# A change to a kernel

A Trainium2 kernel in raw Bass. Each change is traced through the code before it is run; then its result is given, and at the end why.

## The inputs

From the reference program:

~~~python
kernel_name = 'mk_prb_d1_jaxref_r4_2d4126'
~~~

The reference program's inputs, by name, type and shape:

~~~text
L0_attn_x: float32 [8, 512, 256]
L0_attn_W_q: float32 [256, 256]
L0_attn_b_q: float32 [256]
L0_attn_W_k: float32 [256, 256]
L0_attn_b_k: float32 [256]
L0_attn_W_v: float32 [256, 256]
L0_attn_b_v: float32 [256]
L0_attn_W_o: float32 [256, 256]
L0_attn_b_o: float32 [256]
L0_attn_rel_k_table: float32 [5, 16]
L0_attn_rel_v_table: float32 [5, 16]
L0_ffn_W_r: float32 [256, 256]
L0_ffn_W_k: float32 [256, 256]
L0_ffn_W_v: float32 [256, 256]
L0_ffn_mu_r: float32 [256]
L0_ffn_mu_k: float32 [256]
~~~

## The kernel

This version passes the check below. Parts that the changes do not touch are left out, as marked.

~~~python
from contextlib import ExitStack
import concourse.bass as bass
from concourse import mybir
F32 = mybir.dt.float32
F16 = mybir.dt.float16
ALU = mybir.AluOpType
ACT = mybir.ActivationFunctionType
P = 128
HEADS, HD = 16, 16
CH = 2
GROUP = 4
STEPS = 8
SLOTS = 8
LEAD = 3
SCALE = 0.25
M_UNIT = 64.0
MASKED = -1e30
EPS = 1e-5
ROOT_GUESS = 0x5F3759DF
NEWTON = 3
KEY_AT = [768, 0, 512, 384]
HEAD_COLS = 1280
FILLS = [
# ... lines 24 to 29 left out
FILL_SLOT = {0: 0, 1: 1, 3: 2, 4: 3, 6: 4}
MAX_BANK = [n % 3 for n in range(STEPS * SLOTS - 1)] + [1]
JOBS = [
    ("xf", 0, 1, 0, 0, [0]),
    ("xf", 1, 1, 1, 1, [3]),
    ("heads", 2, -1, 0, 0, [4]),
    ("ffn_v", 1, 0, 0, 1, [5, 6, 7, 8]),
    ("q", 0, 1, 0, 0, [9, 11]),
    ("m", 1, 0, 0, 1, [11]),
    ("k", 0, 1, 0, 1, [13, 15]),
    ("q", 1, 1, 1, 0, [16, 19]),
    ("heads", 3, -1, 1, 1, [20]),
    ("k", 1, 1, 1, 0, [21, 23]),
    ("m", 2, 0, 1, 1, [25]),
    ("v", 0, 1, 0, 1, [28, 29, 30, 30]),
    ("pairs", 0, 1, 0, 0, [29]),
# ... lines 46 to 50 left out
    ("o", 1, -1, 1, 1, [40, 41, 42, 43]),
    ("m", 3, 0, 2, 0, [41]),
    ("v", 1, 1, 1, 0, [43, 44, 45, 45]),
    ("ffn_k", 0, 1, 0, 1, [46, 47]),
    ("heads", 1, 0, 3, 0, [50]),
    ("ffn_k", 1, 1, 1, 1, [51, 53]),
    ("gate", 0, 1, 0, 0, [52, 54, 55, 56]),
    ("m", 0, 1, 3, 1, [58]),
    ("ffn_v", 0, 1, 1, 0, [58, 59, 60, 61]),
    ("gate", 1, 1, 1, 1, [61, 62, 63, 63]),
]
BANK_OF = {(what, which): bank for what, which, _, _, bank, _ in JOBS}
class Batch:
    def __init__(self, offset, register=None):
        self.offset, self.register = offset, register
    def __add__(self, n):
        return Batch(self.offset + n, self.register)
    def __sub__(self, n):
        return self + -n
    @property
    def parity(self):
        return self.offset % 2
    def real(self, batches):
        return self.register is not None or 0 <= self.offset < batches
    def is_first(self, offset):
        return self.register is None and self.offset == offset
    def index(self):
        return self.offset if self.register is None else self.register * 2 + self.offset
class Count:
    def __init__(self, sem, n, first, unit=1):
        self.sem, self.n, self.first, self.unit = sem, n, first, unit
    def after(self, it, pos):
        fixed = (self.n * (it.offset - self.first[0]) + pos - self.first[1] + 1) * self.unit
        if it.register is None:
            return self.sem, max(fixed, 0)
        assert fixed > 0, "an event before the first, in the loop"
        return self.sem, it.register * (2 * self.n * self.unit) + fixed
    def happened(self, it, pos):
        return it.register is not None or (it.offset, pos) >= self.first
def rwkv_attention_block(nc, x, W_q, b_q, W_k, b_k, W_v, b_v, W_o, b_o, rel_k, rel_v, W_r, W_fk, W_fv,
                         mu_r, mu_k, out):
    BATCHES, SEQ, E = x.shape
    TB = SEQ // P
    NG = HEADS // GROUP
# ... lines 95 to 97 left out
    with ExitStack() as ctx:
        def sb(name, shape, dt=F32):
            return ctx.enter_context(nc.sbuf_tensor(name, shape, dt))
        def sem(name):
            return ctx.enter_context(nc.semaphore(name))
        w_q, w_k, w_v, w_o = (sb(f"w_{n}", [P, CH, E]) for n in "qkvo")
        w_rT, w_fkT, w_fvT = (sb(n, [P, CH, E]) for n in ("w_rT", "w_fkT", "w_fvT"))
        rel_row = sb("rel_row", [1, 3, HD])
        cols = sb("cols", [P, 6, CH])
        rel_v_all = sb("rel_v_all", [P, 3, HD])
# ... lines 108 to 116 left out
        stats = sb("stats", [P, TB, 6])
        mean_var = sb("mean_var", [P, TB, 2])
        rstd, var_eps, root_a, root_b, neg_mean = (sb(n, [P, TB]) for n in ("rstd", "var_eps", "root_a", "root_b", "neg_mean"))
        xn = sb("xn", [P, TB, E])
        xf = sb("xf", [P, CH, SEQ + 1])
        dx = sb("dx", [P, CH, SEQ])
        xr = sb("xr", [P, CH, SEQ])
        xk = dx
        qf = sb("qf", [P, CH, SEQ])
        kf = sb("kf", [P, CH, SEQ])
        qh, ql, kh, kl = (sb(n, [P, CH, SEQ], F16) for n in ("qh", "ql", "kh", "kl"))
        band_prod = sb("band_prod", [P, 2, CH, SEQ])
        pair_rows = sb("pair_rows", [P, SEQ])
        band = [sb(f"band{i}", [P, TB, 2, HEADS]) for i in range(2)]
        v0 = [sb(f"v0_{i}", [P, TB, HEADS, 2 * HD]) for i in range(2)]
        v_own = [sb(f"v_own{i}", [P, TB, E]) for i in range(2)]
        v_prev = [sb(f"v_prev{i}", [P, TB, E]) for i in range(2)]
        v_next = sb("v_next", [P, TB, E])
        ffn_act = sb("ffn_act", [P, CH, SEQ])
        gate = sb("gate", [P, TB, E])
        q_stack = [sb(f"q_stack{g}", [P, GROUP, SEQ], F16) for g in range(NG)]
        k_stack = [sb(f"k_stack{g}", [P, GROUP, SEQ], F16) for g in range(NG)]
        probs = [sb(f"probs{i}", [P, GROUP, HEAD_COLS]) for i in range(2)]
        staging = probs[1][:, :, :].rearrange("p h n -> p (h n)")
        rows = staging[0:1, 0:6 * E].rearrange("p (r n) -> p r n", n=E)
        b_k_row = staging[0:1, 6 * E:7 * E]
        mu_rows = staging[0:1, 7 * E:9 * E].rearrange("p (r n) -> p r n", n=E)
        b_v_all = staging[:, 9 * E:10 * E]
        spill = [sb(f"spill{i}", [P, SEQ], F16) for i in range(3)]
        mx = [sb(f"mx{g}", [P, GROUP, TB]) for g in range(NG)]
        beside = sb("beside", [P, TB, HEADS])
        m16 = [sb(f"m16_{g}", [P, GROUP, TB], F16) for g in range(NG)]
# ... lines 149 to 157 left out
        inv = sb("inv", [P, TB, GROUP])
        num = sb("num", [P, TB, GROUP, HD])
        y = sb("y", [P, TB, E])
        yT = sb("yT", [P, CH, SEQ])
        split_q = [nc.dram_tensor(f"split_q{c}", (2 * P, SEQ), F16, kind="Internal").ap() for c in range(CH)]
        split_k = [nc.dram_tensor(f"split_k{c}", (2 * P, SEQ), F16, kind="Internal").ap() for c in range(CH)]
        bank = [ctx.enter_context(nc.psum_tensor(f"bank{i}", [P, 512], F32)) for i in range(8)]
        max_bank, fill_bank, o_bank, spare = bank[0:3], bank[3:5], bank[5], bank[6:8]
        weights_in = [sem(f"w_{n}_in") for n in ("q", "k", "v", "o", "ffn")]
        rows_in = sem("rows_in")
        consts_ready, vconsts_ready, turned_weights, cols_made = (
            sem(n) for n in ("consts_ready", "vconsts_ready", "turned_weights", "cols_made"))
        weights_taken, cols_taken, rows_ready, zeros_ready = (
            sem(n) for n in ("weights_taken", "cols_taken", "rows_ready", "zeros_ready"))
        pool_waited, dve_waited, sp_waited = sem("pool_waited"), sem("dve_waited"), sem("sp_waited")
        def count(name, n, first, unit=1):
            return Count(sem(name), n, first, unit)
        x_loaded = count("x_loaded", 1, (-2, 0), 16)
# ... lines 176 to 179 left out
        xn_turned = count("xn_turned", 2, (-1, 0))
        xf_stored = count("xf_stored", 2, (-1, 0))
        q_made = count("q_made", 2, (-1, 0))
        q_taken = count("q_taken", 2, (-1, 0))
        q_low = count("q_low", 2, (-1, 0))
        k_made = count("k_made", 2, (-1, 0))
# ... lines 186 to 190 left out
        pairs_summed = count("pairs_summed", 1, (-1, 0))
        pairs_taken = count("pairs_taken", 1, (-1, 0))
        band_turned = count("band_turned", 1, (-1, 0))
        band_taken = count("band_taken", 1, (-1, 0))
        v_made = count("v_made", 2, (-1, 0))
        v_stored = count("v_stored", 2, (-1, 0))
        v_shifted = count("v_shifted", 3, (-1, 0), 16)
        dx_made = count("dx_made", 2, (-1, 0))
        mixed = count("mixed", 4, (-1, 0))
        ffn_k_made = count("ffn_k_made", 2, (-1, 0))
        relu_made = count("relu_made", 2, (-1, 0))
        ffn_k_taken = count("ffn_k_taken", 2, (-1, 0))
# ... lines 203 to 231 left out
        o_made = count("o_made", 2, (1, 0))
# ... lines 233 to 236 left out
        def spare_free(job, it):
            n, at, bank = job - 1, it, JOBS[job][4]
            while True:
                if n < 0:
                    n, at = n + len(JOBS), at - 1
                what, _, ahead, pos, b, _ = JOBS[n]
                if b == bank and (at.offset < -1 or (at + ahead).real(BATCHES)):
                    return last_read[what].after(at, pos)
                n -= 1
        def iterations(eng, body):
            for b in (-2, -1, 0):
                body(Batch(b))
            with eng.Fori(0, 3) as i:
                body(Batch(1, i))
                body(Batch(2, i))
            for b in (7, 8):
                body(Batch(b))
        def has_ln(it):
            return it.register is not None or it.offset <= 6
        def max_target(it, s):
            return (it, s + LEAD) if s + LEAD < STEPS else (it + 1, s + LEAD - STEPS)
        def max_back(n):
            back = 1
            while MAX_BANK[n - back] != MAX_BANK[n]:
                back += 1
            return back
        SETTLE = {1: (0, 1), 3: (0, 2), 5: (0, 3), 7: (1, 0)}
        TAIL = {0: (-1, 2), 2: (-1, 3), 4: (0, 0), 6: (0, 1)}
        TAKE = (5, 21, 38, 51)
        BAND = {1: (-1, 3), 3: (0, 0), 5: (0, 1), 7: (0, 2)}
        block = ctx.enter_context(nc.Block())
        @block.sync
        def _(sp):
            def load_weights():
                for n, (src, dst) in enumerate(((W_q, w_q), (W_k, w_k), (W_v, w_v), (W_o, w_o))):
                    sp.dma_start(dst[:, :, :], src.rearrange("(c p) n -> p c n", p=P)).then_inc(weights_in[n], 16)
                for n, src in enumerate((W_r, W_fk, W_fv)):
                    sp.dma_start(probs[0][:, n, 0:CH * E].rearrange("p (c n) -> p c n", c=CH),
                                 src.rearrange("(c p) n -> p c n", p=P)).then_inc(weights_in[4], 16)
# ... lines 276 to 291 left out
            def store_split(it, c):
                for n, (src, dst, half, ready) in enumerate((
                        (qh, split_q, 0, q_taken), (ql, split_q, 1, q_low),
                        (kh, split_k, 0, k_high), (kl, split_k, 1, k_low))):
                    if n == 0 and (it.register is not None or it.offset >= 0):
                        for g in (2 * c, 2 * c + 1):
                            sp.wait_ge(*stack_loaded[g].after(it if g == 3 else it - 1, 5))
                            sp.sem_inc(sp_waited, 1)
                    sp.wait_ge(*ready.after(it, c))
                    sp.dma_start(dst[c].rearrange("(h l e) t -> h l e t", l=2, e=HD)[:, half, :, :],
                                 src[:, c, :]).then_inc(split_stored[c].sem, 16)
# ... lines 303 to 345 left out
        def _(pool):
# ... lines 347 to 370 left out
            def split_q_low(it, c):
                pool.wait_ge(*q_taken.after(it, c))
                pool.wait_ge(*split_stored[c].after(it - 1, 3))
                nc.gpsimd.tensor_tensor(ql[:, c, :], qf[:, c, :], qh[:, c, :], ALU.subtract).then_inc(q_low.sem, 1)
            def split_k_low(it, c):
                pool.wait_ge(*k_high.after(it, c))
                pool.wait_ge(*split_stored[c].after(it - 1, 3))
                nc.gpsimd.tensor_tensor(kl[:, c, :], kf[:, c, :], kh[:, c, :], ALU.subtract).then_inc(k_low.sem, 1)
            def body(it):
                nxt = it + 1
                for s in range(STEPS):
                    if s == 0 and it.real(BATCHES):
                        pool.wait_ge(*gate_taken.after(it - 1, 1))
                        pool.sem_inc(pool_waited, 1)
                        g2 = gate[:, 2:4, :]
                        nc.gpsimd.tensor_scalar(g2, g2, 0.5, 0.5, ALU.mult, ALU.add).then_inc(gate_ready.sem, 1)
                    if s == 0 and nxt.real(BATCHES):
                        for c in range(CH):
                            pool.wait_ge(*xf_stored.after(it, c))
                            if c == 0:
                                pool.wait_ge(*ffn_k_made.after(it - 1, 1))
                            nc.gpsimd.tensor_tensor(dx[:, c, :], xf[:, c, 0:SEQ], xf[:, c, 1:SEQ + 1],
                                                    ALU.subtract).then_inc(dx_made.sem, 1)
# ... lines 394 to 416 left out
                                                    channel_multiplier=-1).then_inc(probs_masked.sem, 1)
                    if s == 1 and nxt.real(BATCHES):
                        split_q_low(it, 0)
                    if s in BAND and (it + BAND[s][0]).real(BATCHES):
                        at, g = it + BAND[s][0], BAND[s][1]
                        pos = g + 1
                        e_own = band_exp[g][:, 0].rearrange("p h t -> p t h")
# ... lines 424 to 455 left out
        def _(act):
# ... lines 457 to 462 left out
            act.dma_start(b_v_all[:, :], b_v.rearrange("(o n) -> o n", o=1).to_broadcast([P, E])).then_inc(rows_in, 16)
            act.dma_start(b_o_all[:, :], b_o.rearrange("(o n) -> o n", o=1).to_broadcast([P, E])).then_inc(rows_in, 16)
            def take_weights():
                for n, dst in enumerate((w_rT, w_fkT, w_fvT)):
                    act.wait_ge(turned_weights, n + 1)
                    nc.scalar.activation(dst[:, :, :], bank[3 + n][:, :].rearrange("p (c n) -> p c n", c=CH),
                                         ACT.Copy).then_inc(weights_taken, 1)
            def take_cols():
                act.wait_ge(cols_made, 1)
                nc.scalar.activation(cols[:, :, :], o_bank[:, 0:12].rearrange("p (a c) -> p a c", c=CH),
                                     ACT.Copy).then_inc(cols_taken, 1)
                act.wait_ge(cols_taken, 1)
            def take_gate(it, j):
                act.wait_ge(*gate_made.after(it, j))
                act.wait_ge(*ffn_added.after(it if j else it - 1, 1 - j))
                nc.scalar.activation(gate[:, 2 * j:2 * j + 2, :],
                                     spare[BANK_OF["gate", j]][:, :].rearrange("p (t n) -> p t n", t=2),
                                     ACT.Tanh, scale=0.5).then_inc(gate_taken.sem, 1)
            def body(it):
                nxt, late = it + 1, it - 1
                for s in range(STEPS):
                    for k in range(SLOTS):
# ... lines 485 to 494 left out
                        if n in (1, 4) and nxt.real(BATCHES):
                            c = n // 4
                            act.wait_ge(*xn_turned.after(it, c))
                            act.wait_ge(*mixed.after(late, 3))
                            nc.scalar.activation(xf[:, c, 1:SEQ + 1], spare[BANK_OF["xf", c]][:, :],
                                                 ACT.Copy).then_inc(xf_stored.sem, 1)
                        if s in SETTLE and n == {1: 12, 3: 26, 5: 42, 7: 59}[s] and (it + SETTLE[s][0]).real(BATCHES):
                            at, g = it + SETTLE[s][0], SETTLE[s][1]
                            act.wait_ge(*m_turned.after(at, g - 1))
                            before = (at, g - 1) if g else (at - 1, 3)
# ... lines 505 to 527 left out
                                                 bias=cols[:, 1, c:c + 1]).then_inc(k_high.sem, 1)
                        if n == 30 and nxt.real(BATCHES):
                            act.wait_ge(*pairs_summed.after(it, 0))
                            act.wait_ge(*band_turned.after(late, 0))
                            nc.scalar.activation(pair_rows[:, :], spare[BANK_OF["pairs", 0]][:, :],
                                                 ACT.Copy).then_inc(pairs_taken.sem, 1)
                        if n == 32 and nxt.real(BATCHES):
                            act.wait_ge(*band_turned.after(it, 0))
# ... lines 536 to 545 left out
                        if n in (34, 36) and late.real(BATCHES):
                            c = (n - 34) // 2
                            act.wait_ge(*y_turned.after(it, c))
                            nc.scalar.activation(yT[:, c, :], spare[BANK_OF["yT", c]][:, :],
                                                 ACT.Copy).then_inc(yT_stored.sem, 1)
                        if n in (48, 54) and nxt.real(BATCHES):
                            c = (n - 48) // 6
                            act.wait_ge(*ffn_k_made.after(it, c))
                            act.wait_ge(*ffn_k_taken.after(late, c))
                            nc.scalar.activation(ffn_act[:, c, :], spare[BANK_OF["ffn_k", c]][:, :],
                                                 ACT.Relu).then_inc(relu_made.sem, 1)
                        if n in range(43, 48) and has_ln(it):
                            if n < 43 + TB:
                                t = n - 43
                                if t == 0:
                                    act.wait_ge(*ln_step.after(it, 1))
                                    act.wait_ge(*xn_turned.after(it, 1))
                                nc.scalar.activation(xn[:, t, :], x_nat[it.parity][:, t, :], ACT.Identity,
                                                     bias=neg_mean[:, t:t + 1]).then_inc(centred.sem, 1)
                            if n > 43:
                                t = n - 44
                                act.wait_ge(*centred.after(it, t))
                                last = nc.scalar.activation(xn[:, t, :], xn[:, t, :], ACT.Copy, scale=rstd[:, t:t + 1])
                                if t == TB - 1:
# ... lines 570 to 590 left out
        def _(dve):
            def start_setup():
                dve.wait_ge(rows_in, 8 * 16)
                per_head = "p (h d) -> p h d"
                first_rel = rel_row[:, 0, :].unsqueeze(1).to_broadcast([1, HEADS, HD])
                nc.vector.tensor_tensor(rows[0:1, 1, :].rearrange(per_head, d=HD),
                                        b_k_row[:, :].rearrange(per_head, d=HD), first_rel, ALU.add)
                for n, r in ((2, 2), (3, 1)):
                    nc.vector.tensor_tensor(rows[0:1, n, :].rearrange(per_head, d=HD),
                                            rel_row[:, r, :].unsqueeze(1).to_broadcast([1, HEADS, HD]), first_rel,
                                            ALU.subtract)
                nc.vector.tensor_scalar(rows[0:1, 4:6, :], mu_rows[:, :, :], -1.0, 1.0, ALU.mult,
                                        ALU.add).then_inc(rows_ready, 1)
                for r in range(3):
                    nc.vector.tensor_tensor(v_bias[:, r, :].rearrange(per_head, d=HD),
                                            b_v_all[:, :].rearrange(per_head, d=HD),
                                            rel_v_all[:, r, :].unsqueeze(1).to_broadcast([P, HEADS, HD]),
                                            ALU.add).then_inc(vconsts_ready, 1)
            def finish_setup():
                dve.wait_ge(vconsts_ready, 3)
                dve.wait_ge(consts_ready, 15)
                dve.wait_ge(cols_taken, 1)
# ... lines 613 to 652 left out
            def settle_max(it, s):
                at, g = it + SETTLE[s][0], SETTLE[s][1]
                apart = beside[:, :, GROUP * g:GROUP * (g + 1)].rearrange("p t h -> p h t")
                dve.wait_ge(*max_taken.after(at, 8 * (2 * g + 1 - LEAD) + 7))
                if g == 0:
                    dve.wait_ge(*beside_made.after(at - 1, 2))
                nc.vector.scalar_tensor_tensor(m16[g][:, :, :], mx[g][:, :, :], -1.0 / M_UNIT, apart,
                                               ALU.mult, ALU.min).then_inc(m_rounded.sem, 1)
            def prepare_band(it, n):
                scores = band[(it + 1).parity]
                if n == 0:
                    dve.wait_ge(*band_taken.after(it, 0))
                    made = nc.vector.memset(scores[0:1, 0, 1, :], MASKED)
                elif n == 1:
                    dve.wait_ge(*beside_made.after(it, 0))
                    made = nc.vector.tensor_tensor(beside[:, :, :], scores[:, :, 0, :], scores[:, :, 1, :], ALU.max)
                else:
                    dve.wait_ge(*beside_made.after(it, 1))
                    made = nc.vector.tensor_scalar(beside[:, :, :], beside[:, :, :], -1.0 / M_UNIT, None, ALU.mult)
                made.then_inc(beside_made.sem, 1)
            def shift_band(it, s):
                at, g = it + SETTLE[s][0], SETTLE[s][1]
                pair = band[at.parity][:, :, :, GROUP * g:GROUP * (g + 1)]
                dve.wait_ge(*m_rounded.after(at, g - 1))
                dve.wait_ge(*band_exped.after(at - 1, g - 1))
                for n in range(2):
                    last = nc.vector.scalar_tensor_tensor(band_arg[g][:, n], m16[g][:, :, :], M_UNIT,
                                                          pair[:, :, n, :].rearrange("p t h -> p h t"),
                                                          ALU.mult, ALU.add)
                last.then_inc(band_shifted.sem, 1)
            def body(it):
                nxt, late = it + 1, it - 1
                for s in range(STEPS):
                    for k in range(SLOTS):
                        n = SLOTS * s + k
                        if it.is_first(-1):
                            if n == 0:
                                start_setup()
                            if n == 10:
                                finish_setup()
                            if n in (15, 16, 20, 24):
                                g = (15, 16, 20, 24).index(n)
# ... lines 695 to 706 left out
                        if n in (18, 19, 26, 27) and nxt.real(BATCHES):
                            c, part = (n - 18) // 8, (n - 18) % 8
                            if part == 0:
                                dve.wait_ge(*k_high.after(it, c))
                                dve.wait_ge(*q_taken.after(it, c))
                                dve.wait_ge(*pairs_summed.after(late, 0))
                                nc.vector.scalar_tensor_tensor(band_prod[:, 0, c, :], kf[:, c, :], cols[:, 2, c:c + 1],
                                                               qf[:, c, :], ALU.add, ALU.mult)
                            else:
                                nc.vector.scalar_tensor_tensor(band_prod[:, 1, c, 1:SEQ], kf[:, c, 0:SEQ - 1],
                                                               cols[:, 3, c:c + 1], qf[:, c, 1:SEQ],
                                                               ALU.add, ALU.mult).then_inc(k_taken.sem, 1)
                        if n in (11, 12, 13, 14) and nxt.real(BATCHES):
                            c = (n - 11) % 2
                            dst, row = (xr, 4) if n < 13 else (xk, 5)
                            dve.wait_ge(*dx_made.after(it, c))
                            if n >= 13:
                                dve.wait_ge(*mixed.after(it, c))
                            nc.vector.scalar_tensor_tensor(dst[:, c, :], dx[:, c, :], cols[:, row, c:c + 1],
                                                           xf[:, c, 1:SEQ + 1], ALU.mult,
                                                           ALU.add).then_inc(mixed.sem, 1)
                        if n in (31, 32, 33, 46, 47, 48) and nxt.real(BATCHES):
                            j, r = (n - 31) // 15, (n - 31) % 15
                            src = spare[BANK_OF["v", j]][:, :].rearrange("p (t h d) -> p t h d", t=2, h=HEADS)
                            if r == 0:
                                dve.wait_ge(*v_made.after(it, j))
                            if n == 31:
                                dve.wait_ge(*v_shifted.after(late, 2))
                                dve.wait_ge(*band_values.after(it, 0))
                            ts = slice(2 * j, 2 * j + 2)
                            dst = (v0[nxt.parity][:, ts, :, 0:HD],
# ... lines 738 to 754 left out
                            nc.vector.scalar_tensor_tensor(ffn_act[:, c, :], spare[BANK_OF["ffn_k", c]][:, :], 0.0,
                                                           ffn_act[:, c, :], ALU.max, ALU.mult).then_inc(ffn_k_taken.sem, 1)
# ... lines 757 to 775 left out
                        if at.real(BATCHES):
                            g, i, qb = pair // 2, 2 * (pair % 2) + k // 4, TB - 1 - k % 4
                            width = P * (qb + 1)
                            dve.wait_ge(*max_scored.after(it, 8 * s + k))
                            dve.sem_inc(dve_waited, 1)
                            nc.vector.tensor_tensor_reduce(out=spill[MAX_BANK[n]][:, 0:width], in0=max_bank[MAX_BANK[n]][:, 0:width],
                                                           in1=key_mask[:, SEQ - width:SEQ], scale=1.0,
                                                           scalar=MASKED, op0=ALU.add, op1=ALU.max,
                                                           accum_out=mx[g][:, i, qb:qb + 1]).then_inc(max_taken.sem, 1)
# ... lines 785 to 787 left out
        def _(pe):
            def turn_weights():
                pe.wait_ge(weights_in[4], 3 * 16)
                pe.wait_ge(cols_taken, 1)
                for n in range(3):
                    for ci in range(CH):
                        for di in range(CH):
                            at = E * di + P * ci
                            last = nc.tensor.transpose(bank[3 + n][:, E * ci + P * di:E * ci + P * (di + 1)],
                                                       probs[0][:, n, at:at + P], ident[:, :])
                    last.then_inc(turned_weights, 1)
            def turn_rows():
                pe.wait_ge(rows_ready, 1)
                for r in range(6):
                    for c in range(CH):
                        last = nc.tensor.matmul(o_bank[:, CH * r + c:CH * r + c + 1], rows[0:1, r, P * c:P * (c + 1)],
                                                one[:, :], start=True, stop=True)
                last.then_inc(cols_made, 1)
            def wait_for_setup(n):
                if n == 0:
                    pe.wait_ge(consts_ready, 15)
                if n == 4:
                    turn_rows()
                if n == 9:
                    pe.wait_ge(weights_in[0], 16)
                if n == 13:
                    pe.wait_ge(weights_in[1], 16)
                if n == 26:
                    turn_weights()
                    pe.wait_ge(weights_in[2], 16)
                    pe.wait_ge(weights_in[3], 16)
                if n == 40:
                    pe.wait_ge(zeros_ready, NG)
                    pe.wait_ge(vconsts_ready, NG + 3)
                if n == 46:
                    pe.wait_ge(weights_taken, 3)
            def spare_work(it, job, n):
                what, which, ahead, pos, b, parts = JOBS[job]
                of, late, dst = it + ahead, it - 1, spare[b]
                token_blocks = dict(v=(w_v, xf, 1, v_made), o=(w_o, yT, 0, o_made), gate=(w_rT, xr, 0, gate_made),
                                    ffn_v=(w_fvT, ffn_act, 0, ffn_v_made))
                channel_blocks = dict(q=(w_q, xf, 1, q_made), k=(w_k, xf, 1, k_made), ffn_k=(w_fkT, xk, 0, ffn_k_made))
                if n == 0:
                    pe.wait_ge(*spare_free(job, it))
                if what in token_blocks:
# ... lines 833 to 847 left out
                        last.then_inc(done.sem, 1)
                elif what in channel_blocks:
                    if n == 0:
                        if what == "ffn_k":
                            pe.wait_ge(*mixed.after(it, 3))
                        else:
                            pe.wait_ge(*xf_stored.after(it, 1))
                    weights, src, first, done = channel_blocks[what]
                    last = nc.tensor.matmul(dst[:, :], weights[:, n, P * which:P * (which + 1)],
                                            src[:, n, first:first + SEQ], start=(n == 0), stop=(n == CH - 1))
                    if n == CH - 1:
                        last.then_inc(done.sem, 1)
                elif what == "heads":
                    pe.wait_ge(*o_taken.after(of, which + 2))
# ... lines 862 to 939 left out
_INS = ["L0_attn_x", "L0_attn_W_q", "L0_attn_b_q", "L0_attn_W_k", "L0_attn_b_k", "L0_attn_W_v", "L0_attn_b_v",
        "L0_attn_W_o", "L0_attn_b_o", "L0_attn_rel_k_table", "L0_attn_rel_v_table", "L0_ffn_W_r", "L0_ffn_W_k",
        "L0_ffn_W_v", "L0_ffn_mu_r", "L0_ffn_mu_k"]
def kernel(**inputs):
# ... lines 944 to 949 left out
    for name in _INS:
        a = _np.ascontiguousarray(inputs[name])
        arrays[f"in_{name}_dram"] = a
        args.append(nc.dram_tensor(f"in_{name}_dram", a.shape, _mybir.dt.from_np(a.dtype), kind="ExternalInput").ap())
    shape = inputs["L0_attn_x"].shape
    args.append(nc.dram_tensor("out_0_dram", shape, _mybir.dt.float32, kind="ExternalOutput").ap())
# ... lines 956 to 959 left out
~~~

## The check

Each version is built for the chip and then run in the instruction-level simulator with its race detector on. The run must end, and the outputs must be finite and agree with the reference within bounds. A version can fail by a data race, a semaphore race, a deadlock, NaN or inf, wrong values, a read of memory that it has not written, or a refusal by the build. The simulator fills memory that was never written with NaN and refuses most reads of bytes that still belong to an earlier tile. The race detector takes semaphore waits and drains, with what follows from them, as order. Queue order serves between TensorE's matmuls and transposes, except in the row-tile case below; on another engine it does not order a compute instruction's write after an earlier compute instruction's read, whatever the distance. It also counts as data races, when nothing orders them, two engines on one PSUM bank and 32-partition quadrant, reads included; two matmuls from different row tiles of one tiling mode into one bank and quadrant; and two Pool instructions in which different Q7 cores both read or both write the same 16 partitions, the cores being counted from each operand's start partition. A wait on an engine's compute instruction covers its earlier compute instructions. Most reads of SBUF or PSUM bytes last written under another tensor's name are refused, padding included.

## Change 1, to the kernel above

~~~diff
--- before.py
+++ after.py
@@ -3,6 +3,8 @@
 from concourse import mybir
 F32 = mybir.dt.float32
 F16 = mybir.dt.float16
+F32R = mybir.dt.float32r
+I32 = mybir.dt.int32
 ALU = mybir.AluOpType
 ACT = mybir.ActivationFunctionType
 P = 128
@@ -15,6 +17,7 @@
 SCALE = 0.25
 M_UNIT = 64.0
 MASKED = -1e30
+HIGH_BITS = -4096
 EPS = 1e-5
 ROOT_GUESS = 0x5F3759DF
 NEWTON = 3
@@ -34,12 +37,12 @@
     ("xf", 1, 1, 1, 1, [3]),
     ("heads", 2, -1, 0, 0, [4]),
     ("ffn_v", 1, 0, 0, 1, [5, 6, 7, 8]),
-    ("q", 0, 1, 0, 0, [9, 11]),
+    ("q", 0, 1, 0, 0, [9, 9, 10, 10, 11, 11]),
     ("m", 1, 0, 0, 1, [11]),
-    ("k", 0, 1, 0, 1, [13, 15]),
-    ("q", 1, 1, 1, 0, [16, 19]),
+    ("k", 0, 1, 0, 1, [13, 13, 14, 14, 15, 15]),
+    ("q", 1, 1, 1, 0, [16, 16, 17, 17, 19, 19]),
     ("heads", 3, -1, 1, 1, [20]),
-    ("k", 1, 1, 1, 0, [21, 23]),
+    ("k", 1, 1, 1, 0, [21, 21, 22, 22, 23, 23]),
     ("m", 2, 0, 1, 1, [25]),
     ("v", 0, 1, 0, 1, [28, 29, 30, 30]),
     ("pairs", 0, 1, 0, 0, [29]),
@@ -51,9 +54,9 @@
     ("o", 1, -1, 1, 1, [40, 41, 42, 43]),
     ("m", 3, 0, 2, 0, [41]),
     ("v", 1, 1, 1, 0, [43, 44, 45, 45]),
-    ("ffn_k", 0, 1, 0, 1, [46, 47]),
+    ("ffn_k", 0, 1, 0, 1, [46, 46, 46, 47, 47, 47]),
     ("heads", 1, 0, 3, 0, [50]),
-    ("ffn_k", 1, 1, 1, 1, [51, 53]),
+    ("ffn_k", 1, 1, 1, 1, [51, 51, 52, 52, 53, 53]),
     ("gate", 0, 1, 0, 0, [52, 54, 55, 56]),
     ("m", 0, 1, 3, 1, [58]),
     ("ffn_v", 0, 1, 1, 0, [58, 59, 60, 61]),
@@ -100,8 +103,9 @@
             return ctx.enter_context(nc.sbuf_tensor(name, shape, dt))
         def sem(name):
             return ctx.enter_context(nc.semaphore(name))
-        w_q, w_k, w_v, w_o = (sb(f"w_{n}", [P, CH, E]) for n in "qkvo")
-        w_rT, w_fkT, w_fvT = (sb(n, [P, CH, E]) for n in ("w_rT", "w_fkT", "w_fvT"))
+        w_v, w_o, w_rT, w_fvT = (sb(n, [P, CH, E]) for n in ("w_v", "w_o", "w_rT", "w_fvT"))
+        w_high = [sb(f"w_high_{n}", [P, CH, E], F32R) for n in ("q", "k", "fkT")]
+        w_low = [sb(f"w_low_{n}", [P, CH, E], F32R) for n in ("q", "k", "fkT")]
         rel_row = sb("rel_row", [1, 3, HD])
         cols = sb("cols", [P, 6, CH])
         rel_v_all = sb("rel_v_all", [P, 3, HD])
@@ -117,21 +121,25 @@
         stats = sb("stats", [P, TB, 6])
         mean_var = sb("mean_var", [P, TB, 2])
         rstd, var_eps, root_a, root_b, neg_mean = (sb(n, [P, TB]) for n in ("rstd", "var_eps", "root_a", "root_b", "neg_mean"))
-        xn = sb("xn", [P, TB, E])
+        turns = sb("turns", [P, TB * E])
+        xn = turns[:, :].rearrange("p (t n) -> p t n", n=E)
+        pair_rows = turns[:, 0:SEQ]
+        yT = turns[:, :].rearrange("p (c n) -> p c n", n=SEQ)
         xf = sb("xf", [P, CH, SEQ + 1])
         dx = sb("dx", [P, CH, SEQ])
         xr = sb("xr", [P, CH, SEQ])
         xk = dx
+        x_high, x_low = (sb(n, [P, CH, SEQ], F32R) for n in ("x_high", "x_low"))
+        cut = sb("cut", [P, SEQ])
         qf = sb("qf", [P, CH, SEQ])
         kf = sb("kf", [P, CH, SEQ])
         qh, ql, kh, kl = (sb(n, [P, CH, SEQ], F16) for n in ("qh", "ql", "kh", "kl"))
         band_prod = sb("band_prod", [P, 2, CH, SEQ])
-        pair_rows = sb("pair_rows", [P, SEQ])
         band = [sb(f"band{i}", [P, TB, 2, HEADS]) for i in range(2)]
         v0 = [sb(f"v0_{i}", [P, TB, HEADS, 2 * HD]) for i in range(2)]
         v_own = [sb(f"v_own{i}", [P, TB, E]) for i in range(2)]
         v_prev = [sb(f"v_prev{i}", [P, TB, E]) for i in range(2)]
-        v_next = sb("v_next", [P, TB, E])
+        v_next = band_prod[:, 0, :, :].rearrange("p c n -> p (c n)").rearrange("p (t n) -> p t n", n=E)
         ffn_act = sb("ffn_act", [P, CH, SEQ])
         gate = sb("gate", [P, TB, E])
         q_stack = [sb(f"q_stack{g}", [P, GROUP, SEQ], F16) for g in range(NG)]
@@ -142,7 +150,6 @@
         b_k_row = staging[0:1, 6 * E:7 * E]
         mu_rows = staging[0:1, 7 * E:9 * E].rearrange("p (r n) -> p r n", n=E)
         b_v_all = staging[:, 9 * E:10 * E]
-        spill = [sb(f"spill{i}", [P, SEQ], F16) for i in range(3)]
         mx = [sb(f"mx{g}", [P, GROUP, TB]) for g in range(NG)]
         beside = sb("beside", [P, TB, HEADS])
         m16 = [sb(f"m16_{g}", [P, GROUP, TB], F16) for g in range(NG)]
@@ -158,7 +165,6 @@
         inv = sb("inv", [P, TB, GROUP])
         num = sb("num", [P, TB, GROUP, HD])
         y = sb("y", [P, TB, E])
-        yT = sb("yT", [P, CH, SEQ])
         split_q = [nc.dram_tensor(f"split_q{c}", (2 * P, SEQ), F16, kind="Internal").ap() for c in range(CH)]
         split_k = [nc.dram_tensor(f"split_k{c}", (2 * P, SEQ), F16, kind="Internal").ap() for c in range(CH)]
         bank = [ctx.enter_context(nc.psum_tensor(f"bank{i}", [P, 512], F32)) for i in range(8)]
@@ -167,8 +173,8 @@
         rows_in = sem("rows_in")
         consts_ready, vconsts_ready, turned_weights, cols_made = (
             sem(n) for n in ("consts_ready", "vconsts_ready", "turned_weights", "cols_made"))
-        weights_taken, cols_taken, rows_ready, zeros_ready = (
-            sem(n) for n in ("weights_taken", "cols_taken", "rows_ready", "zeros_ready"))
+        weights_taken, cols_taken, rows_ready, zeros_ready, w_halved = (
+            sem(n) for n in ("weights_taken", "cols_taken", "rows_ready", "zeros_ready", "w_halved"))
         pool_waited, dve_waited, sp_waited = sem("pool_waited"), sem("dve_waited"), sem("sp_waited")
         def count(name, n, first, unit=1):
             return Count(sem(name), n, first, unit)
@@ -196,6 +202,12 @@
         v_stored = count("v_stored", 2, (-1, 0))
         v_shifted = count("v_shifted", 3, (-1, 0), 16)
         dx_made = count("dx_made", 2, (-1, 0))
+        x_halved = count("x_halved", 2, (-1, 0))
+        x_high_made = count("x_high_made", 2, (-1, 0))
+        xk_high_made = count("xk_high_made", 2, (-1, 0))
+        x_rested = count("x_rested", 2, (-1, 0))
+        xk_halved = count("xk_halved", 2, (-1, 0))
+        xk_rested = count("xk_rested", 2, (-1, 0))
         mixed = count("mixed", 4, (-1, 0))
         ffn_k_made = count("ffn_k_made", 2, (-1, 0))
         relu_made = count("relu_made", 2, (-1, 0))
@@ -264,11 +276,12 @@
         TAIL = {0: (-1, 2), 2: (-1, 3), 4: (0, 0), 6: (0, 1)}
         TAKE = (5, 21, 38, 51)
         BAND = {1: (-1, 3), 3: (0, 0), 5: (0, 1), 7: (0, 2)}
+        w_whole = [probs[0][:, n, 640:640 + CH * E].rearrange("p (c n) -> p c n", n=E) for n in range(3)]
         block = ctx.enter_context(nc.Block())
         @block.sync
         def _(sp):
             def load_weights():
-                for n, (src, dst) in enumerate(((W_q, w_q), (W_k, w_k), (W_v, w_v), (W_o, w_o))):
+                for n, (src, dst) in enumerate(((W_q, w_whole[0]), (W_k, w_whole[1]), (W_v, w_v), (W_o, w_o))):
                     sp.dma_start(dst[:, :, :], src.rearrange("(c p) n -> p c n", p=P)).then_inc(weights_in[n], 16)
                 for n, src in enumerate((W_r, W_fk, W_fv)):
                     sp.dma_start(probs[0][:, n, 0:CH * E].rearrange("p (c n) -> p c n", c=CH),
@@ -386,6 +399,10 @@
                         nc.gpsimd.tensor_scalar(g2, g2, 0.5, 0.5, ALU.mult, ALU.add).then_inc(gate_ready.sem, 1)
                     if s == 0 and nxt.real(BATCHES):
                         for c in range(CH):
+                            pool.wait_ge(*x_high_made.after(it, c))
+                            nc.gpsimd.tensor_tensor(x_low[:, c, :], xf[:, c, 1:SEQ + 1], x_high[:, c, :].bitcast(F32),
+                                                    ALU.subtract).then_inc(x_rested.sem, 1)
+                        for c in range(CH):
                             pool.wait_ge(*xf_stored.after(it, c))
                             if c == 0:
                                 pool.wait_ge(*ffn_k_made.after(it - 1, 1))
@@ -417,6 +434,11 @@
                                                     channel_multiplier=-1).then_inc(probs_masked.sem, 1)
                     if s == 1 and nxt.real(BATCHES):
                         split_q_low(it, 0)
+                    if s == 4 and nxt.real(BATCHES):
+                        for c in range(CH):
+                            pool.wait_ge(*xk_high_made.after(it, c))
+                            nc.gpsimd.tensor_tensor(x_low[:, c, :], xk[:, c, :], x_high[:, c, :].bitcast(F32),
+                                                    ALU.subtract).then_inc(xk_rested.sem, 1)
                     if s in BAND and (it + BAND[s][0]).real(BATCHES):
                         at, g = it + BAND[s][0], BAND[s][1]
                         pos = g + 1
@@ -463,7 +485,7 @@
             act.dma_start(b_v_all[:, :], b_v.rearrange("(o n) -> o n", o=1).to_broadcast([P, E])).then_inc(rows_in, 16)
             act.dma_start(b_o_all[:, :], b_o.rearrange("(o n) -> o n", o=1).to_broadcast([P, E])).then_inc(rows_in, 16)
             def take_weights():
-                for n, dst in enumerate((w_rT, w_fkT, w_fvT)):
+                for n, dst in enumerate((w_rT, w_whole[2], w_fvT)):
                     act.wait_ge(turned_weights, n + 1)
                     nc.scalar.activation(dst[:, :, :], bank[3 + n][:, :].rearrange("p (c n) -> p c n", c=CH),
                                          ACT.Copy).then_inc(weights_taken, 1)
@@ -495,9 +517,17 @@
                         if n in (1, 4) and nxt.real(BATCHES):
                             c = n // 4
                             act.wait_ge(*xn_turned.after(it, c))
+                            act.wait_ge(*v_made.after(late, 1))
                             act.wait_ge(*mixed.after(late, 3))
                             nc.scalar.activation(xf[:, c, 1:SEQ + 1], spare[BANK_OF["xf", c]][:, :],
                                                  ACT.Copy).then_inc(xf_stored.sem, 1)
+                        if n in (3, 7, 35, 37) and nxt.real(BATCHES):
+                            c = (n % 32) // 5
+                            halved, done = (x_halved, x_high_made) if n < 8 else (xk_halved, xk_high_made)
+                            act.wait_ge(*halved.after(it, c))
+                            act.wait_ge(*(ffn_k_made.after(late, 1) if n < 8 else k_made.after(it, 1)))
+                            nc.scalar.activation(x_high[:, c, :], cut[:, :],
+                                                 ACT.Copy).then_inc(done.sem, 1)
                         if s in SETTLE and n == {1: 12, 3: 26, 5: 42, 7: 59}[s] and (it + SETTLE[s][0]).real(BATCHES):
                             at, g = it + SETTLE[s][0], SETTLE[s][1]
                             act.wait_ge(*m_turned.after(at, g - 1))
@@ -528,7 +558,7 @@
                                                  bias=cols[:, 1, c:c + 1]).then_inc(k_high.sem, 1)
                         if n == 30 and nxt.real(BATCHES):
                             act.wait_ge(*pairs_summed.after(it, 0))
-                            act.wait_ge(*band_turned.after(late, 0))
+                            act.wait_ge(*xn_turned.after(it, 1))
                             nc.scalar.activation(pair_rows[:, :], spare[BANK_OF["pairs", 0]][:, :],
                                                  ACT.Copy).then_inc(pairs_taken.sem, 1)
                         if n == 32 and nxt.real(BATCHES):
@@ -546,6 +576,7 @@
                         if n in (34, 36) and late.real(BATCHES):
                             c = (n - 34) // 2
                             act.wait_ge(*y_turned.after(it, c))
+                            act.wait_ge(*band_taken.after(it, 0))
                             nc.scalar.activation(yT[:, c, :], spare[BANK_OF["yT", c]][:, :],
                                                  ACT.Copy).then_inc(yT_stored.sem, 1)
                         if n in (48, 54) and nxt.real(BATCHES):
@@ -554,16 +585,19 @@
                             act.wait_ge(*ffn_k_taken.after(late, c))
                             nc.scalar.activation(ffn_act[:, c, :], spare[BANK_OF["ffn_k", c]][:, :],
                                                  ACT.Relu).then_inc(relu_made.sem, 1)
-                        if n in range(43, 48) and has_ln(it):
-                            if n < 43 + TB:
-                                t = n - 43
+                        if n in range(44, 49) and has_ln(it):
+                            if n < 44 + TB:
+                                t = n - 44
                                 if t == 0:
                                     act.wait_ge(*ln_step.after(it, 1))
-                                    act.wait_ge(*xn_turned.after(it, 1))
+                                    if nxt.real(BATCHES):
+                                        act.wait_ge(*band_turned.after(it, 0))
+                                    if late.real(BATCHES):
+                                        act.wait_ge(*o_made.after(it, 1))
                                 nc.scalar.activation(xn[:, t, :], x_nat[it.parity][:, t, :], ACT.Identity,
                                                      bias=neg_mean[:, t:t + 1]).then_inc(centred.sem, 1)
-                            if n > 43:
-                                t = n - 44
+                            if n > 44:
+                                t = n - 45
                                 act.wait_ge(*centred.after(it, t))
                                 last = nc.scalar.activation(xn[:, t, :], xn[:, t, :], ACT.Copy, scale=rstd[:, t:t + 1])
                                 if t == TB - 1:
@@ -606,6 +640,24 @@
                                             b_v_all[:, :].rearrange(per_head, d=HD),
                                             rel_v_all[:, r, :].unsqueeze(1).to_broadcast([P, HEADS, HD]),
                                             ALU.add).then_inc(vconsts_ready, 1)
+            def halve_weights(n):
+                whole, high, low = w_whole[n], w_high[n], w_low[n]
+                part = cut[:, :].rearrange("p (c n) -> p c n", c=CH)
+                nc.vector.tensor_scalar(part.bitcast(I32), whole[:, :, :].bitcast(I32), HIGH_BITS, None,
+                                        ALU.bitwise_and).then_inc(w_halved, 1)
+                dve.wait_ge(w_halved, 3 * n + 1)
+                nc.vector.tensor_copy(high[:, :, :], part).then_inc(w_halved, 1)
+                dve.wait_ge(w_halved, 3 * n + 2)
+                nc.vector.tensor_tensor(low[:, :, :], whole[:, :, :], high[:, :, :].bitcast(F32),
+                                        ALU.subtract).then_inc(w_halved, 1)
+            def halve_x(it, c, src, made, done):
+                dve.wait_ge(*(x_high_made if made is xf_stored else xk_high_made).after(it, c - 1))
+                if made is xf_stored:
+                    dve.wait_ge(*xf_stored.after(it, c))
+                else:
+                    dve.wait_ge(*mixed.after(it, 2 + c))
+                nc.vector.tensor_scalar(cut[:, :].bitcast(I32), src.bitcast(I32), HIGH_BITS, None,
+                                        ALU.bitwise_and).then_inc(done.sem, 1)
             def finish_setup():
                 dve.wait_ge(vconsts_ready, 3)
                 dve.wait_ge(consts_ready, 15)
@@ -688,6 +740,12 @@
                         if it.is_first(-1):
                             if n == 0:
                                 start_setup()
+                                for w in range(2):
+                                    dve.wait_ge(weights_in[w], 16)
+                                    halve_weights(w)
+                            if n == 29:
+                                dve.wait_ge(weights_taken, 2)
+                                halve_weights(2)
                             if n == 10:
                                 finish_setup()
                             if n in (15, 16, 20, 24):
@@ -710,17 +768,24 @@
                                 dve.wait_ge(*k_high.after(it, c))
                                 dve.wait_ge(*q_taken.after(it, c))
                                 dve.wait_ge(*pairs_summed.after(late, 0))
+                                dve.wait_ge(*v_shifted.after(late, 2))
                                 nc.vector.scalar_tensor_tensor(band_prod[:, 0, c, :], kf[:, c, :], cols[:, 2, c:c + 1],
                                                                qf[:, c, :], ALU.add, ALU.mult)
                             else:
                                 nc.vector.scalar_tensor_tensor(band_prod[:, 1, c, 1:SEQ], kf[:, c, 0:SEQ - 1],
                                                                cols[:, 3, c:c + 1], qf[:, c, 1:SEQ],
                                                                ALU.add, ALU.mult).then_inc(k_taken.sem, 1)
-                        if n in (11, 12, 13, 14) and nxt.real(BATCHES):
-                            c = (n - 11) % 2
-                            dst, row = (xr, 4) if n < 13 else (xk, 5)
+                        if n in (2, 6) and nxt.real(BATCHES):
+                            c = n // 6
+                            halve_x(it, c, xf[:, c, 1:SEQ + 1], xf_stored, x_halved)
+                        if n in (34, 35) and nxt.real(BATCHES):
+                            c = n - 34
+                            halve_x(it, c, xk[:, c, :], None, xk_halved)
+                        if n in (13, 14, 15, 16) and nxt.real(BATCHES):
+                            c = (n - 13) % 2
+                            dst, row = (xr, 4) if n < 15 else (xk, 5)
                             dve.wait_ge(*dx_made.after(it, c))
-                            if n >= 13:
+                            if n >= 15:
                                 dve.wait_ge(*mixed.after(it, c))
                             nc.vector.scalar_tensor_tensor(dst[:, c, :], dx[:, c, :], cols[:, row, c:c + 1],
                                                            xf[:, c, 1:SEQ + 1], ALU.mult,
@@ -731,7 +796,7 @@
                             if r == 0:
                                 dve.wait_ge(*v_made.after(it, j))
                             if n == 31:
-                                dve.wait_ge(*v_shifted.after(late, 2))
+                                dve.wait_ge(*pairs_summed.after(it, 0))
                                 dve.wait_ge(*band_values.after(it, 0))
                             ts = slice(2 * j, 2 * j + 2)
                             dst = (v0[nxt.parity][:, ts, :, 0:HD],
@@ -778,7 +843,7 @@
                             width = P * (qb + 1)
                             dve.wait_ge(*max_scored.after(it, 8 * s + k))
                             dve.sem_inc(dve_waited, 1)
-                            nc.vector.tensor_tensor_reduce(out=spill[MAX_BANK[n]][:, 0:width], in0=max_bank[MAX_BANK[n]][:, 0:width],
+                            nc.vector.tensor_tensor_reduce(out=max_bank[MAX_BANK[n]][:, 0:width], in0=max_bank[MAX_BANK[n]][:, 0:width],
                                                            in1=key_mask[:, SEQ - width:SEQ], scale=1.0,
                                                            scalar=MASKED, op0=ALU.add, op1=ALU.max,
                                                            accum_out=mx[g][:, i, qb:qb + 1]).then_inc(max_taken.sem, 1)
@@ -809,9 +874,9 @@
                 if n == 4:
                     turn_rows()
                 if n == 9:
-                    pe.wait_ge(weights_in[0], 16)
+                    pe.wait_ge(w_halved, 3)
                 if n == 13:
-                    pe.wait_ge(weights_in[1], 16)
+                    pe.wait_ge(w_halved, 6)
                 if n == 26:
                     turn_weights()
                     pe.wait_ge(weights_in[2], 16)
@@ -820,13 +885,14 @@
                     pe.wait_ge(zeros_ready, NG)
                     pe.wait_ge(vconsts_ready, NG + 3)
                 if n == 46:
+                    pe.wait_ge(w_halved, 9)
                     pe.wait_ge(weights_taken, 3)
             def spare_work(it, job, n):
                 what, which, ahead, pos, b, parts = JOBS[job]
                 of, late, dst = it + ahead, it - 1, spare[b]
                 token_blocks = dict(v=(w_v, xf, 1, v_made), o=(w_o, yT, 0, o_made), gate=(w_rT, xr, 0, gate_made),
                                     ffn_v=(w_fvT, ffn_act, 0, ffn_v_made))
-                channel_blocks = dict(q=(w_q, xf, 1, q_made), k=(w_k, xf, 1, k_made), ffn_k=(w_fkT, xk, 0, ffn_k_made))
+                channel_blocks = dict(q=(0, q_made), k=(1, k_made), ffn_k=(2, ffn_k_made))
                 if n == 0:
                     pe.wait_ge(*spare_free(job, it))
                 if what in token_blocks:
@@ -848,14 +914,14 @@
                         last.then_inc(done.sem, 1)
                 elif what in channel_blocks:
                     if n == 0:
-                        if what == "ffn_k":
-                            pe.wait_ge(*mixed.after(it, 3))
-                        else:
-                            pe.wait_ge(*xf_stored.after(it, 1))
-                    weights, src, first, done = channel_blocks[what]
-                    last = nc.tensor.matmul(dst[:, :], weights[:, n, P * which:P * (which + 1)],
-                                            src[:, n, first:first + SEQ], start=(n == 0), stop=(n == CH - 1))
-                    if n == CH - 1:
+                        pe.wait_ge(*(xk_rested if what == "ffn_k" else x_rested).after(it, 1))
+                    w, done = channel_blocks[what]
+                    ci, pair = n // 3, n % 3
+                    weights = (w_high, w_high, w_low)[pair][w]
+                    src = (x_high, x_low, x_high)[pair]
+                    last = nc.tensor.matmul(dst[:, :], weights[:, ci, P * which:P * (which + 1)],
+                                            src[:, ci, :], start=(n == 0), stop=(n == 3 * CH - 1))
+                    if n == 3 * CH - 1:
                         last.then_inc(done.sem, 1)
                 elif what == "heads":
                     pe.wait_ge(*o_taken.after(of, which + 2))
~~~

### Trace

**Step 1, the hunks in order.**
- New dtype names `F32R` and `I32`, and the constant `HIGH_BITS`.
- The JOBS part lists for q, k and ffn_k go from 2 entries to 6.
- `w_q`, `w_k`, `w_fkT` become `w_high`/`w_low` triples. `w_whole` is a view of `probs[0][:, n, 640:1152]`.
- `turns` [P, 1024] now holds `xn`, `pair_rows` and `yT`. `x_high`, `x_low` and `cut` are added. `v_next` becomes a view of `band_prod[:, 0]`. `spill` goes, and the max reduction writes back into `max_bank`.
- Added: semaphore `w_halved` and six counts (`x_halved`, `x_high_made`, `xk_high_made`, `x_rested`, `xk_halved`, `xk_rested`).
- Pool: `x_low` subtractions at s=0 and s=4.
- ACT: an extra wait before `xf`, `x_high` copies at n=3, 7, 35, 37, changed waits at n=30 and n=34/36, and the LN block moved from 43..47 to 44..48.
- DVE: `halve_weights`, `halve_x`, mixing moved from 11..14 to 13..16, and moved `v_shifted`/`pairs_summed` waits.
- PE: waits on `w_halved`, and three matmuls per chunk.

**Step 2, matmul parts.** Six parts give `ci, pair = n // 3, n % 3`: (0,0),(0,1),(0,2),(1,0),(1,1),(1,2). Start falls at n=0 and stop at n=5. The products are high·high, high·low and low·high. Output is [128, 512] in fp32, one bank. Both operands are F32R in each case, so the dtypes match. Dropping low·low leaves a small error.

**Step 3, weights.** `w_whole[0]` and `[1]` are loaded by SP, and DVE waits `weights_in[w]` for 16 before reading. `w_halved` runs 1, 2, 3, then 4, 5, 6, then 7, 8, 9, and the waits `3 * n + 1` and `3 * n + 2` fit. The second masking write to `cut` follows the wait for 2, which covers the earlier `tensor_copy` read. `w_whole[2]` is written by ACT as `weights_taken` 2, which DVE awaits at n=29. PE waits 3, 6 and 9. Columns 640..1151 lie inside 1280 and clear of the raw weights in 0..511. Later zeroing of `probs[0]` is in left-out lines.

**Step 4, is `cut` overwritten while ACT still reads it?** Each c=1 write waits for the c=0 copy.
- At n=2, c=0 waits only `x_high_made` of the previous iteration, whereas the last reader was ACT's n=37 copy. The wait `xf_stored.after(it, c)` names an ACT instruction issued after that copy, and covers it.
- At n=29 and n=34, the earlier DVE waits on `k_high` (n=18, n=26) cover ACT's n=7 copy.

**Step 5, `x_high` and `x_low` reuse.** ACT at n=3 waits `ffn_k_made.after(late, 1)`, the last PE reader. That PE work itself waited `xk_rested`, so the Pool read is covered too. At n=35, `k_made.after(it, 1)` covers q, k and `x_rested`. Pool's `x_low` writes follow ACT's done semaphores, so they inherit these orders. Pool's later rewrite of `dx` waits `ffn_k_made`, which implies `xk_rested`, so Pool's own read of `xk` is ordered.

**Step 6, xf.** The new readers are DVE's `halve_x` and Pool's `x_low`. ACT's `mixed.after(late, 3)` follows DVE n=6 on DVE's own queue, and follows `dx_made`, which comes after both Pool subtractions. PE's v job reads are closed by the added `v_made` wait.

**Step 7, `v_next` on `band_prod[:, 0]`.** The first v write at n=31 waits `pairs_summed.after(it, 0)`, PE's last read of the products. The next product write at n=18 waits `v_shifted.after(late, 2)`, the last DMA reading `v_next`. The wait moved earlier in the same queue, so n=31 keeps its cover.

**Step 8, max in place.** `tensor_tensor_reduce` reads one PSUM operand and writes fp32 to the same PSUM addresses. Its second input is SBUF. The PSUM rules of the Trainium skill allow VectorE 4-byte writes there and at most one PSUM tensor input. `max_taken` still marks the end for PE.

**Step 9, space.** Weights grow 6 KiB, x halves 8 and `cut` 2. Removed are `pair_rows` 2, `v_next` 4, `spill` 3 and `yT` 4. The net is about +3 KiB, and the total cannot be formed from the printed lines.

**Step 10, which iterations are real.** The loop covers `Batch(1, i)` and `Batch(2, i)` for i=0..2, so it=1..6; it=7 and it=8 are unrolled. Heads 2 and 3 and o carry ahead −1, so it=8 finishes batch 7. Loop bodies treat nxt as real through it=6, which is batch 7. Hence `BATCHES` is 8. At it=7, `nxt` is `Batch(8)`, and `0 <= 8 < 8` is false, while `late` is 6 and real.

**Step 11, `turns` in a middle trip.** `xn` is turned by n=3, `pair_rows` is written at n=30 after `xn_turned.after(it, 1)`, and `yT` is written at n=34 after `band_taken.after(it, 0)`. `xn` is rewritten at n=44 after `band_turned` and `o_made.after(it, 1)`. The lifetimes do not overlap, and at it=1..6 the counts can be met.

**Step 12, `turns` in the last trips.** The n=34 block is guarded by `late.real(BATCHES)`, and the new line inside is unconditional: `act.wait_ge(*band_taken.after(it, 0))`. Is there a `band_taken` event at it=7? The definition is `count("band_taken", 1, (-1, 0))`. For it=6 the target is 1·(6+1)+0−0+1 = 8. For it=7 it is 1·(7+1)+1 = 9.

The chain that leads to it is guarded by `nxt`. ACT's n=30 block makes `pair_rows` under `nxt.real(BATCHES)`, and the n=32 block waits `band_turned.after(it, 0)` under the same guard. The increment itself is in left-out lines, but a turned band needs `pairs_taken`, which stops at it=6. That gives eight events, it=−1..6. `Count.after` clips only below zero, with no cap above.

So ACT at it=7, n=34 waits for 9 with the semaphore at 8. By contrast, the LN hunk guards its own `band_turned` wait with `if nxt.real(BATCHES)`. ACT then stores no `yT`, so PE's o job, and with it the output of batch 6, cannot proceed.

**Step 13, early cycles.** At it=−1, PE's q at n=9 needs `x_rested`, then Pool, ACT n=7, DVE n=6, ACT n=4 and PE's xf at n=3. Each lies earlier in its own queue, so no earlier hang shows.

**Step 14, weighing.** The buffer reuses close, and operand types look legal on the printed lines. Unseen lines around `probs[0]` leave a smaller doubt. The count of 9 against 8 at it=7 holds on every schedule. The forecast is a hang on ACT in the drain iteration, with PE and the output stores behind it.

Verdict before the run: it deadlocks (chance of passing: 5 in 100).

### Result

The version deadlocked.

~~~text
DeadlockException: Deadlock detected!
simulate(): machine quiescent with 7 timeline(s) still parked — deadlock:
  The program has branches, so an instruction said to be still to come may never run.
  Core 0: ACT is stuck at I-2382 (Activation, kernel.py:580): band_taken (Sem141) is 8 and must be >= 9. Everything found on this core that adds to it has run; ACT I-2155 (Activation, kernel.py:566) is the last in program order.
  Core 0: PE is stuck at I-6723 (EventSemaphore, just before kernel.py:929): yT_stored (Sem187) is 12 and must be >= 14. ACT I-2382 (Activation, kernel.py:580) would add 1, but ACT is stuck at it; 3 more instructions would add to it.
  Core 0: SP is stuck at I-434 (DMACopy, kernel.py:345): summed (Sem189) is 12 and must be >= 13. DVE I-4361 (TensorTensor, kernel.py:814) would add 1, but comes 14 instructions after I-4343, where DVE is stuck; 3 more instructions would add to it.
  Core 0: DVE is stuck at I-4343 (EventSemaphore, just before kernel.py:671): heads_turned (Sem182) is 28 and must be >= 29. PE I-6727 (Matmult, kernel.py:929) would add 1, but comes 4 instructions after I-6723, where PE is stuck; 3 more instructions would add to it.
  Core 0: PL is stuck at I-1271 (EventSemaphore, just before kernel.py:432): probs_made (Sem176) is 302 and must be >= 303. ACT I-2384 (Activation, kernel.py:620) would add 1, but comes 1 instruction after I-2382, where ACT is stuck; 17 more instructions would add to it.
~~~

## Trying a fix

Step 12 found this: ACT's `yT` activation waits for `band_taken` 9 at it=7 while Sem141 holds 8. PE's `yT_stored` 12 against 14 follows from it. The wait needs the `nxt.real(BATCHES)` guard of the band work; that also removes the wait for 10 at it=8.

~~~diff
--- before.py
+++ after.py
@@ -577,5 +577,6 @@
                             c = (n - 34) // 2
                             act.wait_ge(*y_turned.after(it, c))
-                            act.wait_ge(*band_taken.after(it, 0))
+                            if nxt.real(BATCHES):
+                                act.wait_ge(*band_taken.after(it, 0))
                             nc.scalar.activation(yT[:, c, :], spare[BANK_OF["yT", c]][:, :],
                                                  ACT.Copy).then_inc(yT_stored.sem, 1)
~~~

Through it=6 the wait stays. In the two drain iterations no new `pair_rows` is written, and `y_turned` follows PE's earlier reads of `turns`. The risk is the unused `xn` pass of it=6: its ACT reads precede the `yT` write of it=7 and need a chain, which likely runs through ACT's later probabilities, PE, DVE and `y_turned`. A fault hidden by the hang is possible but less likely than a pass. Chance of passing: 86 in 100.

The patched version passed the check.

The run confirms that the guard removes the hang and that the check finds no second fault behind it; nothing was run on a chip. It shows that the `xn` reads of it=6 are ordered before the `yT` write of it=7, but not by which chain: the forecast's chain is partly a guess at left-out lines. The patch cures the fault and gives up no part of the change: through it=6 the wait is unchanged.

## Why change 1 failed

The rule comes from the code: a wait may ask for no higher count than the increments that will run can reach, and `Count.after` does not cap its target. Before the change `yT` was a tensor of its own, so its write needed no event of the band work, and the `late` guard was enough.

The repair loses no needed order. The write of `pair_rows` at n=30 has the same `nxt` guard, so at it=7 there is no new `pair_rows` for `yT` to overwrite, and at it=6 ACT has already waited for the last band event.

A chip would be harmed too: the Trainium skill's "Debugging Trainium Hangs" lists unsatisfiable semaphore waits among the causes of hangs (not run on a chip).

The trace in hindsight. The forecast of the trace was right. Step 12 decided it, by setting the `late` guard beside the event's `nxt` range; step 10 supplied the iterations and the 8 batches. The recount gives the same targets.

Step 12 took the number of `band_taken` increments from left-out lines, inferring it from `pairs_taken`; the message settles it. Step 3 left the later zeroing of `probs[0]` open, and step 9 could not form the space total. The patched version, which differs only in the guard, passes and settles both for the check. Step 13's finding of no earlier hang agrees with the message, which has ACT at it=7.

To carry over. When a buffer is shared between stages of a software pipeline and a wait is added across stages, compare the guard around the wait with the guard of the event it names, and compute the target in the last drain iterations, where one stage still runs and the other has ended.
